# A change to a kernel

A Trainium2 kernel in raw Bass. Each change is traced through the code before it is run; then its result is given, and at the end why.

## The inputs

From the reference program:

~~~python
kernel_name = 'mk_adaln_d1_jaxref_r2_58bae6'
_drawn_inputs = setup_inputs
def setup_inputs(seed: int=0):
    np.random.seed(seed)
    _w = jnp.asarray
    def _L0_attn_setup():
        import jax, jax.numpy as jnp
        import numpy as np
        B, T, D, H = (4, 512, 512, 16)
        key = jax.random.key(seed)
        ks = jax.random.split(key, 7)
        x = jax.random.normal(ks[0], (B, T, D), dtype=jnp.float32)
        scale = 0.02
        Wq = jax.random.normal(ks[1], (D, D), dtype=jnp.float32) * scale
        Wk = jax.random.normal(ks[2], (D, D), dtype=jnp.float32) * scale
        Wv = jax.random.normal(ks[3], (D, D), dtype=jnp.float32) * scale
        bq = jax.random.normal(ks[4], (D,), dtype=jnp.float32) * scale
        bk = jax.random.normal(ks[5], (D,), dtype=jnp.float32) * scale
        bv = jax.random.normal(ks[6], (D,), dtype=jnp.float32) * scale
        temperature = jnp.ones((H, 1, 1), dtype=jnp.float32)
        return {'x': x, 'Wq': Wq, 'bq': bq, 'Wk': Wk, 'bk': bk, 'Wv': Wv, 'bv': bv, 'temperature': temperature}
    _L0_attn_in = _L0_attn_setup()
    def _L0_ffn_setup():
        import jax, jax.numpy as jnp
        import numpy as np
        CAPACITY_FACTOR = 0.5
        key = jax.random.key(seed)
        ks = jax.random.split(key, 5)
        B, S, D, F = (4, 2048, 512, 2048)
        scale_in = 1.0 / np.sqrt(D)
        scale_ff = 1.0 / np.sqrt(F)
        return {'hidden_states': jax.random.normal(ks[0], (B, S, D), dtype=jnp.float32), 'w_router': jax.random.normal(ks[1], (D,), dtype=jnp.float32) * scale_in, 'W1': jax.random.normal(ks[2], (D, F), dtype=jnp.float32) * scale_in, 'b1': jnp.zeros((F,), dtype=jnp.float32), 'W2': jax.random.normal(ks[3], (F, D), dtype=jnp.float32) * scale_ff, 'b2': jnp.zeros((D,), dtype=jnp.float32)}
    _L0_ffn_in = _L0_ffn_setup()
    _L0_c = _w((lambda *s: np.random.randn(*s).astype(np.float32) * 0.05)(8, 512))
    _L0_wmod = _w((lambda *s: np.random.randn(*s).astype(np.float32) * 0.05)(512, 6 * 512) * 512 ** (-0.5))
    _d = {'L0_attn_x': _L0_attn_in['x'], 'L0_attn_Wq': _L0_attn_in['Wq'], 'L0_attn_bq': _L0_attn_in['bq'], 'L0_attn_Wk': _L0_attn_in['Wk'], 'L0_attn_bk': _L0_attn_in['bk'], 'L0_attn_Wv': _L0_attn_in['Wv'], 'L0_attn_bv': _L0_attn_in['bv'], 'L0_attn_temperature': _L0_attn_in['temperature'], 'L0_ffn_w_router': _L0_ffn_in['w_router'], 'L0_ffn_W1': _L0_ffn_in['W1'], 'L0_ffn_b1': _L0_ffn_in['b1'], 'L0_ffn_W2': _L0_ffn_in['W2'], 'L0_ffn_b2': _L0_ffn_in['b2'], 'L0_c': _L0_c, 'L0_wmod': _L0_wmod}
    _x0 = _d['L0_attn_x']
    _d['L0_attn_x'] = jax.random.normal(jax.random.fold_in(jax.random.key(seed), 1), (8, 1024, 512), dtype=_x0.dtype)
    del _x0
    return _d
def setup_inputs(seed=0):
    import zlib
    import numpy as np
    out = dict(_drawn_inputs(seed))
    spreads = {'L0_attn_temperature': (1.0, 0.6), 'L0_ffn_b1': (0.0, 0.8), 'L0_ffn_b2': (0.0, 0.711)}
    factors = {'L0_attn_Wq': 6.634,
     'L0_attn_bq': 8.0,
     'L0_attn_Wk': 7.442,
     'L0_attn_bk': 8.0,
     'L0_attn_Wv': 7.631,
     'L0_attn_bv': 8.0}
    for name, (base, spread) in spreads.items():
        noise = np.random.default_rng([zlib.crc32(name.encode()), seed]).standard_normal(out[name].shape)
        drawn = base * np.exp(spread * noise) if base else spread * noise
        out[name] = jnp.asarray(drawn.astype(out[name].dtype))
    for name, factor in factors.items():
        out[name] = (out[name] * factor).astype(out[name].dtype)
    return out
~~~

## The kernel

This version passes the check below. Parts that the changes do not touch are left out, as marked.

~~~python
from contextlib import ExitStack
import concourse.bass as bass
from concourse import mybir
P = 128
B, T, D = 8, 1024, 512
H = 16
DH = D // H
F = 2048
KEEP = T // 2
CC = D // P
FC = F // P
HG = P // DH
TG = HG * DH * 2
SUBS = 2
PAIRS = SUBS * (T // P)
GB = T // TG
NG = B * GB
NQ = T // P
WS = 64.0
EPS = 1e-5
SLOTS = 3
PROBS = 8
BIG = 1.0e6
GATE_MIN = 0.25
# ... lines 25 to 33 left out
AHEAD = 2 * SUBS
class Ranks:
    def __init__(self, nc, ctx):
# ... lines 37 to 43 left out
        self.earlier = sb("earlier", [P, P], BF16)
        self.tok_i = sb("tok_i", [P, B * TB], I32)
        self.e_neg = sb("e_neg", [P, B * TB])
        self.tokens = sb("tokens", [P, B * TB, 2])
# ... lines 48 to 50 left out
        self.before = sb("before", [P, TB])
# ... lines 52 to 57 left out
        self.s_const = sem("s_numbers")
# ... lines 59 to 65 left out
def count_before(nc, dve, r, t, count):
    own = t * P
    if t >= 1:
        dve.wait_ge(r.s_cmp, count(COUNTS, 3 * t - 2))
        nc.vector.tensor_scalar(r.cmp_out[:, 0:own], r.srow[:, 0:own], r.s8[:, t:t + 1], 0.0, ALU.is_ge, ALU.add,
                                accum_out=r.before[:, t:t + 1]).then_inc(r.s_cmp, 1)
def count_above(nc, dve, r, t, count):
    own = t * P
    nc.vector.tensor_scalar(r.cmp_out[:, own:T], r.srow[:, own:T], r.s8[:, t:t + 1], 0.0, ALU.is_gt, ALU.add,
# ... lines 75 to 77 left out
    nc.vector.scalar_tensor_tensor(out=r.tie_out[:], in0=r.srow[:, own:own + P], scalar=r.s8[:, t:t + 1],
                                   in1=r.earlier[:], op0=ALU.is_equal, op1=ALU.mult,
                                   accum_out=r.ties[:, t:t + 1]).then_inc(r.s_cmp, 1)
def find_slots(nc, dve, r, tokens_b, count):
    dve.wait_ge(r.s_cmp, count(COUNTS, COUNTS))
    nc.vector.tensor_tensor(r.rank[:], r.above[:], r.ties[:], ALU.add).then_inc(r.s_rank, 1)
    dve.wait_ge(r.s_rank, count(RANK_STEPS, 1))
    nc.vector.tensor_tensor(r.rank[:], r.rank[:], r.before[:], ALU.add).then_inc(r.s_rank, 1)
    dve.wait_ge(r.s_rank, count(RANK_STEPS, 2))
    nc.vector.tensor_scalar(r.drop[:], r.rank[:], float(KEEP), BIG, ALU.is_ge, ALU.mult).then_inc(r.s_rank, 1)
    dve.wait_ge(r.s_rank, count(RANK_STEPS, 3))
    nc.vector.tensor_copy(r.tok8[:], tokens_b)
    nc.vector.scalar_tensor_tensor(out=r.slot[:], in0=r.rank[:], scalar=r.first[:, 0:1], in1=r.drop[:],
                                   op0=ALU.add, op1=ALU.add).then_inc(r.s_slot, 1)
    nc.vector.tensor_scalar(r.first[:], r.first[:], float(KEEP), None, ALU.add).then_inc(r.s_rank, 1)
# ... lines 93 to 97 left out
def block_phases(nc, x, w_qkv, b_qkv, temperature, w_router, w_ffn, c, w_mod, out, h_rows, mod_rows, sel_rows, score_rows, r):
# ... lines 99 to 101 left out
    W1, b1, W2, b2 = w_ffn
    out_rows = out.rearrange("b t d -> (b t) d")
    sel_b = sel_rows.rearrange("(b k s) w -> b s k w", b=B, s=P)
    x_g = x.rearrange("b (g s h d t) c -> (b g) h t d s c", g=GB, s=SUBS, h=2, t=2)
    out_g = out.rearrange("b (g s h d t) c -> (b g) h t d s c", g=GB, s=SUBS, h=2, t=2)
    h_g = h_rows.rearrange("(n s h d t) c -> n h t d s c", n=NG, s=SUBS, h=2, t=2)
    with ExitStack() as ctx:
# ... lines 109 to 114 left out
        W_LEN, H_LEN, S_LEN, KV_LEN = 2 * CC * D, 2 * CC * 2 * P, 2 * HG * 2 * D, 4 * D
# ... lines 116 to 125 left out
        temp_all = sb("temp_all", [P, H], F32)
        temp_col = sb("temp_col", [P, GB], F32)
# ... lines 128 to 133 left out
        xt = [room3[:, (i + 1) // 2, 2 * ((i + 1) % 2):2 * ((i + 1) % 2) + 2, :] for i in range(3)] + [sb("xt3", [P, SUBS, D], F32)]
        xhat = room3[:, 0, 0:2, :]
        stats1 = sb("stats1", [P, SUBS, 6], F32)
        mv1 = sb("mv1", [P, SUBS, 2], F32)
        var1 = sb("var1", [P, SUBS], F32)
        nmean1 = sb("nmean1", [P, SUBS], F32)
        rstd1 = sb("rstd1", [P, SUBS], F32)
# ... lines 141 to 144 left out
        stacks = [room2[:, 0:S_LEN].rearrange("p (k h n) -> p k h n", k=2, h=HG), sb("stacks1", [P, 2, HG, 2 * D], F16)]
        qT = [sb(f"qT{i}", [P, CC, 2 * P], F32) for i in range(2)]
        qn = sb("qn", [P, 2, 2, 2, DH], F32)
# ... lines 148 to 151 left out
        x2 = [sb(f"x2_{i}", [P, SUBS, D], F32) for i in range(2)]
        stats2 = sb("stats2", [P, SUBS, 6], F32)
        mv2 = sb("mv2", [P, SUBS, 2], F32)
        var2 = sb("var2", [P, SUBS], F32)
        nmean2 = sb("nmean2", [P, SUBS], F32)
        rstd2 = sb("rstd2", [P, SUBS], F32)
        hbuf = sb("hbuf", [P, 2, SUBS, D], F32)
        base = sb("base", [P, 2, SUBS, D], F32)
# ... lines 160 to 162 left out
        cT = sb("cT", [P, CC, DH], F32)
        first_sb = sb("first_sb", [P, D // 2], F32)
        one_row = sb("one_row", [P, 1], F32)
        mod_b = base[:, 0, 0]
        sign, size = hbuf[0:2 * DH, 0, 0], hbuf[0:2 * DH, 0, 1]
        acc = pb("acc", [P, D])
        sc = pb("sc", [P, SLOTS, 2 * D])
# ... lines 170 to 173 left out
        b1_col = sb("b1_col", [P, FC], F32)
# ... lines 175 to 191 left out
        ff2 = [sc[:, 1 + k // 2, (k % 2) * D:(k % 2 + 1) * D] for k in range(KT)]
        ff = [sc[:, 0, k * D:(k + 1) * D] for k in range(2)]
        aux = [pj[:], acc[:]]
        s_stage = [sem(f"s_stage{i}") for i in range(8)]
        s_b = sem("s_b")
# ... lines 197 to 220 left out
        s_bk = sem("s_bk")
        s_rt = sem("s_rt")
# ... lines 223 to 232 left out
        s_modst = sem("s_modst")
        s_stk = [[[sem(f"s_stk{k}{i}{s}") for s in range(SUBS)] for i in range(2)] for k in range(2)]
# ... lines 235 to 237 left out
        s_const = sem("s_const")
        s_v = sem("s_v")
        s_wsplit = sem("s_wsplit")
# ... lines 241 to 243 left out
        s_mod = sem("s_mod")
        s_modc = sem("s_modc")
        s_modv = sem("s_modv")
# ... lines 247 to 250 left out
        s_tok = sem("s_tok")
        s_temp = sem("s_temp")
        s_bias = sem("s_bias")
        v_hi = sem("v_hi")
        s_one = sem("s_one")
# ... lines 256 to 267 left out
        kv_evac = sem("kv_evac")
# ... lines 269 to 277 left out
        qn_done = sem("qn_done")
        pv_done = sem("pv_done")
        acc_free = sem("acc_free")
# ... lines 281 to 295 left out
        LATE_MODS = ((2, 0), (5, 3), (4, 1), (3, 2))
        UNITS = 2 * PAIRS
        RING = UNITS + 1
        T_AT = 20
        LAG = 4
# ... lines 301 to 307 left out
        def pair_no(b, g, p):
            return b * (GB * PAIRS) + (g * PAIRS + p + 1)
        def slot(g, v):
            return sc[:, (g * RING + v) % SLOTS, :]
        assert GB * RING % SLOTS == 0 and GB * UNITS % PROBS == 0
        ALL_PAIRS = NG * PAIRS + LAG
# ... lines 314 to 317 left out
        KEPT_FROM = (FC - CC, FC - CC - 1)
        def nth(n, per, off):
            return n * per + off
        def only(per, off):
# ... lines 322 to 328 stand in the diff
        def _(sp):
            for i in range(2):
                sp.sem_inc(s_st[i], 16)
            def load_x(i, n):
                for h2 in range(2):
                    for t in range(2):
                        at = DH * (2 * h2 + t)
                        sp.dma_start(xt[i][at:at + DH], x_g[n, h2, t]).then_inc(s_x[i], 16)
# ... lines 337 to 342 left out
            sp.dma_start(bk_stage, bk.partition_broadcast(P)).then_inc(s_bk, 16)
            sp.dma_start(temp_all[:], temperature.rearrange("h a b -> (h a b)").partition_broadcast(P)).then_inc(s_bk, 16)
# ... lines 345 to 348 left out
            with nc.allow_non_contiguous_dma(reason="512 biases, once"):
# ... lines 350 to 353 left out
            sp.dma_start(router_row[:], w_router.partition_broadcast(P)).then_inc(s_rt, 16)
            def replicate(m_par, k, split_count, heads=range(HG)):
                src, parts = ((k16, (0, 0, 1, 1)), (v16, (0, 1, 0, 1)))[k]
                sp.wait_ge(kv_split, split_count)
                for hq in heads:
                    for blk in range(P // DH):
                        sp.dma_start(stacks[m_par][DH * blk:DH * (blk + 1), k, hq, :],
                                     src[DH * hq:DH * (hq + 1), parts[blk], :]).then_inc(s_stk[k][m_par][hq // 2], 16)
            def store_rows(n, par):
                for h2 in range(2):
                    for t in range(2):
                        at = DH * (2 * h2 + t)
                        sp.dma_start(h_g[n, h2, t], hbuf[at:at + DH, par]).then_inc(s_st[par], 16)
                        sp.dma_start(out_g[n, h2, t], base[at:at + DH, par]).then_inc(s_st[par], 16)
            sp.wait_ge(s_wsplit, 4)
            replicate(0, 0, 2, range(HG // 2))
# ... lines 370 to 381 stand in the diff
                with nc.allow_non_contiguous_dma(reason="4 byte scores, a few thousand in all"):
                    sp.dma_start(score_rows[k].rearrange("(t p) -> p t", p=P), scores[:, bass.ds(k * TB + AHEAD, TB)]).then_inc(s_sc, 16)
            def load_scores(bat):
                sp.dma_start(r.srow[:], score_rows[bat].partition_broadcast(P)).then_inc(r.s_srow, 16)
            def load_kept(n):
                with nc.allow_non_contiguous_dma(reason="number and weight of 512 tokens"):
# ... lines 388 to 397 left out
                sp.dma_start(stage[:, j % 2], src).then_inc(s_stage[j], 16)
            def body(b, last):
                ahead = [number(b * GB + g + 3 if g + 3 < GB else ((b + 1) % B) * GB + (g + 3) % GB) for g in range(GB)]
                before = [number(b * GB + g - 1 if g >= 1 else ((b + B - 1) % B) * GB + GB - 1) for g in range(GB)]
# ... lines 402 to 407 stand in the diff
                        sp.wait_ge(s_sc, 16 * (B - 1))
                        load_scores(0)
                    if last and g == GB - 1:
                        load_kept(0)
# ... lines 412 to 427 left out
                    if g == 0:
                        for j in range(1, 4):
                            sp.dma_start(rows[:, j, :], mod_rows[b, j].partition_broadcast(P)).then_inc(s_rows, 16)
# ... lines 431 to 436 left out
            sp.wait_ge(pv_done, ALL_PAIRS)
            sp.dma_start(b2_row, b2.partition_broadcast(P)).then_inc(s_b, 16)
            sp.dma_start(gb_row[:, 0], mod_rows[0, 3].partition_broadcast(P)).then_inc(s_gb[0], 16)
            for j in range(4, 7):
                load_weights(j)
            for n in ORDER:
# ... lines 443 to 453 left out
                if n + 1 < B:
                    if n >= 1:
                        sp.wait_ge(s_gbb2, n)
                    sp.dma_start(gb_row[:, (n + 1) % 2], mod_rows[n + 1, 3].partition_broadcast(P)).then_inc(s_gb[(n + 1) % 2], 16)
# ... lines 458 to 463 left out
        def _(pe):
            def scores_of(b, g, p, h2):
                v = ring_at(p, h2)
                hq, i = 2 * (p // NQ) + h2, p % NQ
                pe.wait_ge(slot_free, freed(b, g, v))
                for half in range(2):
                    mm = nc.tensor.matmul(slot(g, v)[:, half * D:(half + 1) * D],
                                          stacks[g % 2][:, 0, hq, i * P:(i + 1) * P],
                                          stacks[g % 2][:, 1, hq, half * D:(half + 1) * D], start=True, stop=True)
                mm.then_inc(score_pe, 1)
            def kv_slice(par, kk, dst=pj[:], parts=False):
                w, p = (wk16, wv16)[kk // 2], kk % 2
                terms = [(cc, a, z) for cc in range(CC) for a, z in ((0, 0), (1, 0), (0, 1))]
                for t, (cc, a, z) in enumerate(terms):
                    if parts and t % 3 == 0:
                        pe.wait_ge(h_part, cc + 1)
                    mm = nc.tensor.matmul(dst, hT16[par][:, a, cc, p * P:(p + 1) * P], w[:, z, cc, :],
# ... lines 481 to 483 left out
                mm.then_inc(kv_pe, 1)
            def q_slice(par, s, dst=pj[:]):
                for ci in range(2):
                    co = 2 * s + ci
                    terms = [(cc, a, z) for cc in range(CC) for a, z in ((0, 0), (1, 0), (0, 1))]
                    for t, (cc, a, z) in enumerate(terms):
                        mm = nc.tensor.matmul(dst[:, ci * 2 * P:(ci + 1) * 2 * P],
# ... lines 491 to 494 left out
                mm.then_inc(q_pe, 1)
            def transposes(dst):
                for cc in range(CC):
                    for s in range(SUBS):
                        mm = nc.tensor.transpose(dst[:, (cc * SUBS + s) * P:(cc * SUBS + s + 1) * P],
                                                 xhat[:, s, cc * P:(cc + 1) * P], ident[:])
                mm.then_inc(t_pe, 1)
            def whole(piece):
                for _ in piece:
                    pass
            def products(p):
                i = p % NQ
                for h2 in range(2):
                    for half in range(2):
                        at = DH * (2 * h2 + half)
                        mm = nc.tensor.matmul(acc[at:at + DH, :], qn[:, (p // 2) % 2, p % 2, h2, :],
                                              probs[:, (2 * p + h2) % PROBS, half * D:(half + 1) * D],
                                              start=(i == 0), stop=(i == NQ - 1))
                return mm
            pe.wait_ge(s_id, 2)
            pe.wait_ge(s_c, 16)
            for cc in range(CC):
                mm = nc.tensor.transpose(pj[:, cc * B:(cc + 1) * B], c_sb[:, cc * P:(cc + 1) * P], ident[0:B, 0:B])
            mm.then_inc(s_ct, 1)
            def first_modulation(cc):
                pe.wait_ge(s_wa[cc], 16)
                for i in range(4):
                    mm = nc.tensor.matmul(first_ps[DH * i:DH * (i + 1), :], cT[:, cc, :], wa_stage[:, cc, i * (D // 2):(i + 1) * (D // 2)],
                                          start=(cc == 0), stop=(cc == CC - 1))
                mm.then_inc(s_mod, 1)
            def late_modulation(cc):
                pe.wait_ge(s_wb[cc], 16)
# ... lines 527 to 533 stand in the diff
                whole(kv_slice(0, kk, kv_first[kk], kk == 0))
            pe.wait_ge(s_ctc, 1)
            for cc in range(CC):
                first_modulation(cc)
            pe.wait_ge(s_first, 1)
            for k in range(2):
                mm = nc.tensor.transpose(first_t[:, k * P:(k + 1) * P], first_sb[:, k * P:(k + 1) * P], ident[:])
            mm.then_inc(s_ct, 1)
            pe.wait_ge(s_xhat, 1)
            transposes(sc[:, 2, :])
            pe.wait_ge(acc_free, 1)
            for s in range(SUBS):
                nc.tensor.matmul(acc[:], ident[:], xhat[:, s, :], start=True, stop=True)
            for kk in range(4):
                keys_or_values(kk)
            pe.wait_ge(kv_evac, 2)
            pe.wait_ge(s_wsplit, 6)
            whole(q_slice(0, 0, q_first[0]))
            whole(q_slice(0, 1, q_first[1]))
# ... lines 553 to 564 stand in the diff
                for kt in range(KT):
                    mm = nc.tensor.transpose(dst[:, kt * P:(kt + 1) * P], hs[n % 2][:, kt, cc * P:(cc + 1) * P], ident[:])
                mm.then_inc(ft_pe, 1)
            def body(b, last):
                for g in range(GB):
                    n4 = b * (GB * 4) + 4 * (g + 1)
                    n2 = b * (GB * 2) + 2 * (g + 1)
                    nxt = (g + 1) % 2
                    end = last and g == GB - 1
                    for p in range(PAIRS):
                        if p % NQ == 0:
# ... lines 576 to 585 stand in the diff
                                cc = KEPT_AT.index(p)
                                if cc == 0:
                                    pe.wait_ge(q_evac, 2 * NG)
                                else:
                                    pe.wait_ge(ft_lo, cc)
                                transpose_kept(0, cc, aux[0])
                        elif p < 12:
                            if p % 3 == 0:
# ... lines 594 to 596 left out
                                else:
                                    pe.wait_ge(kv_evac, n4 + p // 3)
# ... lines 599 to 604 left out
                        elif p % 2 == 0:
                            if p == 12:
                                pe.wait_ge(kv_evac, n4 + 4)
# ... lines 608 to 620 left out
            for p in range(PAIRS, PAIRS + LAG):
                pe.wait_ge(qn_done, B * (GB * PAIRS // 2) + (p - PAIRS) // 2 + 1)
                products(p - LAG).then_inc(pv_done, 1)
            def ff1(n, f):
# ... lines 625 to 631 left out
                for t, (cc, a, z) in enumerate(terms):
                    if f == 0 and t % 3 == 0:
                        pe.wait_ge(ft_lo, nth(n, CC, cc + 1))
                    mm = nc.tensor.matmul(ff[f % 2], w1_16[:, z, cc, f * P:(f + 1) * P], fT16[n % 2][a][:, cc, :],
                                          start=(t == 0), stop=(t == len(terms) - 1))
                mm.then_inc(ff1_pe, 1)
            def ff2_of(n, f, kts=range(KT)):
# ... lines 639 to 641 left out
                for kt in kts:
                    if n and f == 0:
                        pe.wait_ge(acc_out, nth(n - 1, KT, kt + 1))
                    for t, (a, z) in enumerate(((0, 0), (0, 1), (1, 0))):
                        mm = nc.tensor.matmul(ff2[kt], g16[:, nth(n, FC, f) % 3, a, kt * P:(kt + 1) * P], w2_16[:, z, f, :],
                                              start=(f == 0 and t == 0), stop=(f == FC - 1 and t == 2))
                    if f == FC - 1:
                        mm.then_inc(ff2_pe, 1)
            for n in ORDER:
                for f in range(FC):
# ... lines 652 to 657 left out
                    if n + 1 < B and 0 <= cc < CC:
                        if n == 0 and cc == 1:
                            pe.wait_ge(acc_free, 2 * NG + 1)
# ... lines 661 to 667 left out
        def _(act):
            act.dma_start(c_sb, c).then_inc(s_c, 16)
            act.wait_ge(s_const, 1)
            nc.scalar.activation(warm[:], warm[:], ACT.Exp).then_inc(slot_free, 1)
            act.wait_ge(s_ct, 1)
# ... lines 673 to 683 stand in the diff
                    act.wait_ge(kv_split, free)
                nc.scalar.activation(kv32[kk % 2][:], src, ACT.Identity,
                                     scale=tempw_col[:, g:g + 1] if kk < 2 else 1.0 / WS).then_inc(kv_evac, 1)
            def evac_t(src, count, parts=False):
                act.wait_ge(t_pe, count)
                for cc in range(CC):
                    a = nc.scalar.activation(hT32[:, cc, :].rearrange("q (t h d) -> q h t d", t=2, h=HG),
                                             src[:, cc * 2 * P:(cc + 1) * 2 * P].rearrange("q (h t d) -> q h t d", t=2, h=HG),
                                             ACT.Identity, bias=mod_now[:, CC + cc:CC + cc + 1], scale=mod_now[:, cc:cc + 1])
# ... lines 693 to 695 left out
            def evac_q(par, s, count, src=pj[:]):
                act.wait_ge(q_pe, count)
                for ci in range(2):
                    cc = 2 * s + ci
                    a = nc.scalar.activation(qT[par][:, cc, :], src[:, ci * 2 * P:(ci + 1) * 2 * P], ACT.Identity,
                                             bias=bq_col[:, cc:cc + 1], scale=1.0 / WS)
                a.then_inc(q_evac, 1)
            def exp_unit(b, g, p, h2, entries=1):
                u = 2 * p + h2
                act.wait_ge(max_done, unit_no(b, g, u))
                if h2 == 0:
                    act.wait_ge(pv_done, pair_no(b, g, p))
                nc.scalar.activation(probs[:, u % PROBS, :], slot(g, ring_at(p, h2)), ACT.Exp,
                                     bias=nmax[:, u % PROBS:u % PROBS + 1],
# ... lines 710 to 715 stand in the diff
            act.wait_ge(s_w[2], 16)
            act.wait_ge(s_wsplit, 4)
            nc.scalar.activation(wq16[:, 0], w_stage[2], ACT.Identity, scale=WS).then_inc(s_wsplit, 1)
            act.wait_ge(kv_split, 4)
            for blk in range(P // DH):
                act.dma_start(stacks[0][DH * blk:DH * (blk + 1), 1, 0, :], v16[0:DH, blk % 2, :]).then_inc(s_stk[1][0][0], 16)
            act.wait_ge(s_in, 2 * 16)
            for i in range(2):
# ... lines 724 to 732 stand in the diff
                act.wait_ge(s_stage[j], 16)
                if j % 2 == 0:
                    dst = w1_16[:, 0, :, k * D:(k + 1) * D]
                else:
                    dst = w2_16[:, 0, 4 * k:4 * (k + 1), :]
                nc.scalar.activation(dst, stage[:, j % 2], ACT.Identity, scale=WS).then_inc(w_hi, 1)
            def kept_high(n, cc, src):
                act.wait_ge(ft_pe, nth(n, CC, cc + 1))
                nc.scalar.activation(fT16[n % 2][0][:, cc, :], src, ACT.Identity).then_inc(ft_hi, 1)
            def body(b, last):
                for g in range(GB):
                    n4 = b * (GB * 4) + 4 * (g + 1)
# ... lines 745 to 750 stand in the diff
                        if (p == 13 or p == 15) and not end:
                            evac_q((g + 1) % 2, (p - 13) // 2, n2 + (p - 13) // 2 + 1)
                        if last and g == 1 and p == 2:
                            act.wait_ge(s_dot, 2 * (NG - 3) + 1)
                            nc.scalar.activation(r.e_neg[:, 0:LAST * TB], scores[:, AHEAD:AHEAD + LAST * TB], ACT.Exp, scale=-1.0).then_inc(s_exps, 1)
                        if end and p == 3:
                            for k in range(2):
                                for s in range(SUBS):
# ... lines 759 to 766 left out
                        if 2 * p + 2 == T_AT and not no_entry:
                            if g == 2:
                                nc.scalar.activation(mod_now[:], mod_table[:, b + 1, :], ACT.Identity).then_inc(s_now, 1)
# ... lines 770 to 778 left out
            act.wait_ge(s_b, 16)
            HIGH_AT = {2: 3, 4: 4, 6: 5, 7: 6, 9: 7}
            for n in ORDER:
                for f in range(FC):
# ... lines 783 to 786 left out
                    nc.scalar.activation(g32[:, f % 2, :], ff[f % 2], ACT.Gelu_apprx_tanh, bias=b1_col[:, f:f + 1],
# ... lines 788 to 797 left out
        def _(dve):
            nc.vector.memset(warm[:], 0.0).then_inc(s_const, 1)
            nc.vector.memset(minus_half[:], -0.5).then_inc(s_const, 1)
# ... lines 801 to 804 left out
            nc.vector.memset(one_row[:], 0.0).then_inc(s_one, 1)
            dve.wait_ge(s_one, 1)
            nc.vector.memset(one_row[2 * DH:3 * DH], 1.0).then_inc(s_one, 1)
            nc.vector.memset(rsum[:], 1.0)
            nc.vector.memset(qT[1][:], 0.0)
            nc.vector.memset(qn[:], 0.0).then_inc(qn_done, 1)
            nc.vector.memset(acc[:], 0.0).then_inc(acc_free, 1)
            dve.wait_ge(s_ce, 1)
            nc.vector.tensor_scalar(c_exp[:], c_exp[:], 1.0, None, ALU.add).then_inc(s_v, 1)
            dve.wait_ge(s_v, 1)
            nc.vector.reciprocal(c_exp[:], c_exp[:]).then_inc(s_v, 1)
            dve.wait_ge(s_v, 2)
            nc.vector.tensor_tensor(cT[:, :, 0:B], pj[:, 0:CC * B].rearrange("p (c b) -> p c b", c=CC), c_exp[:], ALU.mult).then_inc(s_ctc, 1)
# ... lines 818 to 823 left out
            def aggregate(count):
                wait_alone(s_bn1, count * 2)
                for s in range(SUBS):
                    st = nc.vector.bn_aggr(mv1[:, s, :], stats1[:, s, :])
                st.then_inc(s_agg1, 1)
            for s in range(SUBS):
# ... lines 830 to 833 left out
            for m, add in ((1, 1.0), (0, 0.0)):
                now = mod_now[:, (1 - m) * CC:(2 - m) * CC].rearrange("p (h k) -> p h k", h=2)
                last = nc.vector.tensor_scalar(now, cols[:, m, :, :, 0], add, None, ALU.add)
            last.then_inc(s_now, 1)
            for m, add in ((1, 1.0), (0, 0.0)):
                part = slice((1 - m) * CC, (2 - m) * CC)
                after = mod_table[:, B, part].rearrange("p (h k) -> p h k", h=2)
                nc.vector.tensor_scalar(after, cols[:, m, :, :, B - 1], add, None, ALU.add)
                for h in range(2):
                    table = mod_table[:, 0:B, (1 - m) * CC + 2 * h:(1 - m) * CC + 2 * h + 2].rearrange("p b k -> p k b")
                    last = nc.vector.tensor_scalar(table, cols[:, m, h, :, 0:B], add, None, ALU.add)
            last.then_inc(s_table, 1)
            def split_w(k, w16):
                dve.wait_ge(s_w[k], 16)
                nc.vector.tensor_scalar(w16[:, 0], w_stage[k], WS, None, ALU.mult).then_inc(s_wsplit, 1)
                dve.wait_ge(s_wsplit, 2 * k + 1)
                nc.vector.scalar_tensor_tensor(out=w16[:, 1], in0=w_stage[k], scalar=WS, in1=w16[:, 0],
                                               op0=ALU.mult, op1=ALU.subtract).then_inc(s_wsplit, 1)
            split_w(0, wk16)
            dve.wait_ge(s_temp, 1)
            nc.vector.tensor_scalar(tempw_col[:], temp_col[:], 1.0 / WS, None, ALU.mult).then_inc(s_bias, 1)
            for g in range(GB):
                last = nc.vector.tensor_scalar(k_bias[:, g, :], bk_stage, temp_col[:, g:g + 1], None, ALU.mult)
            last.then_inc(s_bias, 1)
            dve.wait_ge(s_xhat, 1)
            for s in range(SUBS):
# ... lines 860 to 864 left out
            def value_piece(kk):
                dve.wait_ge(kv_split, kk - 1)
                dve.wait_ge(kv_pe, kk + 1)
                dve.wait_ge(kv_evac, kk)
                nc.vector.scalar_tensor_tensor(out=kv32[kk % 2], in0=kv_first[kk], scalar=1.0 / WS, in1=v_bias[:],
                                               op0=ALU.mult, op1=ALU.add).then_inc(kv_evac, 1)
                dve.wait_ge(kv_evac, kk + 1)
                part = v16[:, :, (kk - 2) * D:(kk - 1) * D]
                nc.vector.tensor_copy(part[:, 0], kv32[kk % 2]).then_inc(v_hi, 1)
# ... lines 874 to 899 stand in the diff
                                               accum_out=scores[:, bass.ds(b * (2 * GB) + 2 * g + s + SUBS, 1)]).then_inc(s_dot, 1)
            def gated(b, g, s):
                dve.wait_ge(pv_done, pair_no(b, g, s * NQ + NQ - 1) + LAG)
                if g == 0 and s == 0:
                    dve.wait_ge(s_ga, b * 16 + 16)
                nc.vector.tensor_tensor(x2[g % 2][:, s, :], acc[:], rows[:, 0, :], ALU.mult).then_inc(acc_free, 1)
# ... lines 906 to 908 left out
            def aggregate2(b, g):
                wait_alone(s_bn2, b * (2 * GB) + 2 * (g + 1))
                for s in range(SUBS):
                    st = nc.vector.bn_aggr(mv2[:, s, :], stats2[:, s, :])
                st.then_inc(s_agg2, 1)
            def q_over_sums(b, g, quad):
                par, p = quad % 2, 2 * quad
                s, i = p // NQ, p % NQ
# ... lines 917 to 919 left out
                    dve.wait_ge(q_evac, b * (2 * GB) + 2 * (g + 1))
                dve.wait_ge(inv_done, b * (GB * PAIRS // 2) + g * (PAIRS // 2) + quad + 2)
                at = (i // CC) * P + s * 2 * DH
                nc.vector.tensor_tensor(
# ... lines 924 to 936 stand in the diff
                dve.wait_ge(s_tok, 2 * count)
                nc.vector.reciprocal(r.tokens[:, part, 1], r.e_neg[:, part]).then_inc(s_tok, 1)
            def low_part(j):
                k = j // 2
# ... lines 941 to 945 left out
                nc.vector.scalar_tensor_tensor(out=lo, in0=stage[:, j % 2], scalar=WS, in1=hi, op0=ALU.mult,
# ... lines 947 to 953 left out
            def rank_first(g, p):
# ... lines 955 to 967 left out
                if g == 1 and p == 5:
                    weights(slice(0, LAST * TB), 1)
# ... lines 970 to 973 left out
                if g == 2 and p == 4:
                    dve.wait_ge(s_tok, 3)
                    find_slots(nc, dve, r, r.tokens[:, 0:TB, :], only)
            def body(b, last):
                for g in range(GB):
                    load = not (last and g >= GB - 3)
                    end = last and g == GB - 1
                    for p in range(PAIRS):
                        row_max(b, g, p, 0)
                        if end and p == 2:
                            numbers(0)
# ... lines 985 to 997 stand in the diff
                        if p == 7:
                            aggregate2(b, g)
                        if (p == 9 or p == 13) and load:
                            if p == 9:
# ... lines 1002 to 1012 left out
                        if end and p == PAIRS - 1:
# ... lines 1014 to 1017 left out
            q_over_sums(B, -1, PAIRS // 2 - 1)
# ... lines 1019 to 1021 left out
            def count_tile(n, t):
# ... lines 1023 to 1030 left out
                if t == TB - 1:
                    find_slots(nc, dve, r, r.tokens[:, n * TB:(n + 1) * TB, :], count)
            def update_parts(n):
                par = n % 2
                if n == 0:
                    for i in range(2):
                        dve.wait_ge(s_st[i], 128 * (NG // 2 + i) + 16)
                    dve.wait_ge(s_b, 32)
                dve.wait_ge(s_gb[par], 16 * (n // 2 + 1))
                nc.vector.tensor_tensor(gb_b2[:], gb_row[:, par], b2_row, ALU.mult).then_inc(s_gbb2, 1)
                for kt in range(KT):
                    nc.vector.tensor_scalar(y[par][:, kt, :], gb_row[:, par], kept[:, par, kt, 1:2], None, ALU.mult).then_inc(y_gates, 1)
                dve.wait_ge(s_gbb2, n + 1)
                dve.wait_ge(s_gbs[par], 16 * KT * (n // 2 + 1))
                for kt in range(KT):
                    nc.vector.scalar_tensor_tensor(out=bs[par][:, kt, :], in0=gb_b2[:], scalar=kept[:, par, kt, 1:2],
                                                   in1=bs[par][:, kt, :], op0=ALU.mult, op1=ALU.add).then_inc(y_base, 1)
            def update_scaled(n, kt):
# ... lines 1049 to 1051 left out
                nc.vector.scalar_tensor_tensor(out=y[par][:, kt, :], in0=ff2[kt], scalar=1.0 / WS, in1=y[par][:, kt, :],
                                               op0=ALU.mult, op1=ALU.mult).then_inc(acc_out, 1)
            def update_added(n, kt):
# ... lines 1055 to 1057 left out
                nc.vector.tensor_tensor(y[par][:, kt, :], y[par][:, kt, :], bs[par][:, kt, :], ALU.add).then_inc(y_done, 1)
            LOW_AT = {2: 2, 4: 3, 5: 4, 7: 5, 9: 6, 10: 7}
            TILES_AT = {0: (0, 1), 1: (2, 3), 2: (4,), 3: (5, 6), 4: (7,)}
            for n in ORDER:
                for f in range(FC):
# ... lines 1063 to 1072 left out
                    if n == 0:
                        if f in LOW_AT and f <= 2:
                            low_part(LOW_AT[f])
                        if f == 5:
                            for s in range(SUBS):
# ... lines 1078 to 1083 left out
                        if f == 9:
                            dve.wait_ge(s_hm, B * (3 * GB) + 2)
                            for s in range(SUBS):
# ... lines 1087 to 1089 left out
                        if f == 12:
                            weights(slice(LAST * TB, B * TB), 2)
# ... lines 1092 to 1106 left out
        def _(pool):
# ... lines 1108 to 1111 left out
            pool.wait_ge(s_const, 2)
            nc.gpsimd.memset(scores[:], 0.0)
            nc.gpsimd.memset(r.earlier[:], 1.0).then_inc(r.s_const, 1)
            pool.wait_ge(r.s_const, 1)
            for j in range(P // DH):
                h2, t = j // 2, j % 2
                rows_j = slice(DH * j, DH * (j + 1))
                nc.gpsimd.iota(r.tok_i[rows_j], pattern=[[P, B * TB]], base=2 * DH * h2 + t, channel_multiplier=2)
                part = r.earlier[rows_j].rearrange("q (h t d) -> q h t d", h=2, t=2)
                last = nc.gpsimd.affine_select(out=part, in_=part, compare_op=ALU.is_gt, fill=0.0, base=2 * DH * h2 + t,
                                               pattern=[[-2 * DH, 2], [-1, 2], [-2, DH]], channel_multiplier=2)
            last.then_inc(r.s_const, 1)
            pool.wait_ge(r.s_const, 2)
# ... lines 1125 to 1130 left out
            def normed(dst, src, mv, var, nmean, rstd, s_agg, s_var, s_r, s_out, count):
                wait_alone(s_agg, count)
                nc.gpsimd.tensor_scalar(nmean[:], mv[:, :, 0], -1.0, None, ALU.mult)
                nc.gpsimd.tensor_scalar(var[:], mv[:, :, 1], EPS, None, ALU.add).then_inc(s_var, 1)
# ... lines 1135 to 1137 left out
                for s in range(SUBS):
                    last = nc.gpsimd.tensor_scalar(dst[:, s, :], src[:, s, :], nmean[:, s:s + 1], rstd[:, s:s + 1], ALU.add, ALU.mult)
                last.then_inc(s_out, 1)
            def split_hT(par, count, evacuated):
                wait_alone(*evacuated)
                nc.gpsimd.tensor_scalar(hT16[par][:, 0], hT32[:], 1.0, 1.0, ALU.mult, ALU.mult).then_inc(s_hi, 1)
                pool.wait_ge(s_hi, count)
                nc.gpsimd.tensor_tensor(hT16[par][:, 1], hT32[:], hT16[par][:, 0], ALU.subtract).then_inc(s_ht, 1)
            def split_kv(g, kk, count, own):
                dst = (k16, v16)[kk // 2][:, :, (kk % 2) * D:(kk % 2 + 1) * D]
                row = k_bias[:, g, :] if kk < 2 else v_bias[:]
                pool.wait_ge(kv_evac, count)
                nc.gpsimd.tensor_tensor(kv32[kk % 2][:], kv32[kk % 2][:], row, ALU.add).then_inc(kv_bias, 1)
                wait_alone(kv_bias, own)
                nc.gpsimd.tensor_scalar(dst[:, 0], kv32[kk % 2][:], 1.0, 1.0, ALU.mult, ALU.mult).then_inc(kv_hi, 1)
# ... lines 1153 to 1157 left out
            for cc in range(CC):
                pool.wait_ge(t_part, cc + 1)
                nc.gpsimd.tensor_scalar(hT16[0][:, 0, cc], hT32[:, cc], 1.0, 1.0, ALU.mult, ALU.mult).then_inc(h_hi, 1)
# ... lines 1161 to 1171 left out
            def residual(b, g):
                x2_b = x2[(g + 1) % 2]
                pool.wait_ge(acc_free, b * (GB * SUBS) + g * SUBS + 2)
                nc.gpsimd.tensor_tensor(x2_b[:], x2_b[:], xt[(g + 3) % 4][:], ALU.add).then_inc(x2_done, 1)
# ... lines 1176 to 1179 left out
            def times_row(dst, a, row, op, done):
                nc.gpsimd.tensor_tensor(dst, a, rows[:, row:row + 1, :].broadcast_to([P, SUBS, D]), op).then_inc(s_hm, 1)
                pool.wait_ge(s_hm, done)
            def h_times(b, g):
# ... lines 1184 to 1187 left out
                times_row(h, h, 1, ALU.mult, b * (3 * GB) + 3 * g + 1)
            def h_plus(b, g):
                h = hbuf[:, (g + 1) % 2]
                times_row(h, h, 2, ALU.add, b * (3 * GB) + 3 * g + 2)
            def base_times(b, g):
                par = (g + 1) % 2
                times_row(base[:, par], hbuf[:, par], 3, ALU.mult, b * (3 * GB) + 3 * g + 3)
            def base_plus(b, g):
                par = (g + 1) % 2
# ... lines 1197 to 1203 stand in the diff
                par = n % 2
                wait_alone(s_ids, n + 1)
                for kt in range(KT):
                    nc.gpsimd.indirect_dma_start(hs[par][:, kt, :], None, src,
# ... lines 1208 to 1212 left out
            def body(b, last):
                for g in range(GB):
                    n4 = b * (GB * 4) + 4 * (g + 1)
                    n3 = b * GB + g + 3
# ... lines 1217 to 1222 stand in the diff
                        normed_x((g + 2) % 4, n3)
                    behind_qn(b, g, 1)
                    if end:
                        gather_h(0, h_rows[0:T])
# ... lines 1227 to 1259 left out
            wait_alone(pv_done, ALL_PAIRS)
# ... lines 1261 to 1287 left out
def bass_adaln_block(nc, x, Wq, bq, Wk, bk, Wv, bv, temperature, w_router, W1, b1, W2, b2, c, wmod, out):
    h_rows = nc.dram_tensor("h_rows", (B * T, D), F32, kind="Internal").ap()
    mod_rows = nc.dram_tensor("mod_rows", (B, 4, D), F32, kind="Internal").ap()
    sel_rows = nc.dram_tensor("sel_rows", (B * KEEP, 2), F32, kind="Internal").ap()
    score_rows = nc.dram_tensor("score_rows", (B, T), F32, kind="Internal").ap()
    with ExitStack() as ctx:
        r = Ranks(nc, ctx)
        block_phases(nc, x, (Wq, Wk, Wv), (bq, bk, bv), temperature, w_router, (W1, b1, W2, b2), c, wmod, out, h_rows, mod_rows,
# ... lines 1296 to 1313 left out
~~~

## The check

Each version is built for the chip and then run in the instruction-level simulator with its race detector on. The run must end, and the outputs must be finite and agree with the reference within bounds. A version can fail by a data race, a semaphore race, a deadlock, NaN or inf, wrong values, a read of memory that it has not written, or a refusal by the build. The simulator fills memory that was never written with NaN and refuses most reads of bytes that still belong to an earlier tile. The race detector takes semaphore waits and drains, with what follows from them, as order. Queue order serves between TensorE's matmuls and transposes, except in the row-tile case below; on another engine it does not order a compute instruction's write after an earlier compute instruction's read, whatever the distance. It also counts as data races, when nothing orders them, two engines on one PSUM bank and 32-partition quadrant, reads included; two matmuls from different row tiles of one tiling mode into one bank and quadrant; and two Pool instructions in which different Q7 cores both read or both write the same 16 partitions, the cores being counted from each operand's start partition. A wait on an engine's compute instruction covers its earlier compute instructions. Most reads of SBUF or PSUM bytes last written under another tensor's name are refused, padding included.

## Change 1, to the kernel above

~~~diff
--- before.py
+++ after.py
@@ -322,7 +322,7 @@
             return off
         first_ps = sc[:, 0, 0:D // 2]
         first_t = sc[:, 0, D:D + 2 * P]
-        late_ps = sc[:, 1, 0:D]
+        late_ps = acc[:]
         kv_first = [pj[:], sc[:, 1, D:2 * D], sc[:, 0, 0:D], acc[:]]
         q_first = [pj[:], sc[:, 1, D:2 * D]]
         @block.sync
@@ -370,12 +370,13 @@
             replicate(0, 1, 4, range(1, HG // 2))
             replicate(0, 0, 2, range(HG // 2, HG))
             replicate(0, 1, 4, range(HG // 2, HG))
-            sp.wait_ge(s_modv, 1)
-            for i, (_, row) in enumerate(LATE_MODS):
-                sp.dma_start(mod_rows[:, row], mod_b[DH * i:DH * i + B]).then_inc(s_modst, 16)
-            with nc.allow_non_contiguous_dma(reason="2048 biases, once"):
-                sp.dma_start(b1_col[:], b1.rearrange("(f p) -> p f", p=P)).then_inc(s_b, 16)
-            sp.wait_ge(s_modst, 4 * 16)
+            def store_modulation():
+                sp.wait_ge(s_modv, 1)
+                for i, (_, row) in enumerate(LATE_MODS):
+                    sp.dma_start(mod_rows[:, row], mod_b[DH * i:DH * i + B]).then_inc(s_modst, 16)
+                with nc.allow_non_contiguous_dma(reason="2048 biases, once"):
+                    sp.dma_start(b1_col[:], b1.rearrange("(f p) -> p f", p=P)).then_inc(s_b, 16)
+                sp.wait_ge(s_modst, 4 * 16)
             def number(e):
                 return e if isinstance(e, int) else sp.snap(e)
             def store_scores(k):
@@ -402,6 +403,8 @@
                 batch_before = number((b + B - 1) % B)
                 for g in range(GB):
                     if g == 0:
+                        if b == 0:
+                            store_modulation()
                         sp.wait_ge(acc_free, b * (GB * SUBS) + 2)
                         sp.dma_start(rows[:, 0, :], mod_rows[b, 0].partition_broadcast(P)).then_inc(s_ga, 16)
                     if last and g == 0:
@@ -527,7 +530,7 @@
                 for i, (j, _) in enumerate(LATE_MODS):
                     mm = nc.tensor.matmul(late_ps[DH * i:DH * (i + 1), :], cT[:, cc, :], wb_stage[cc][:, (j - 2) * D:(j - 1) * D],
                                           start=(cc == 0), stop=(cc == CC - 1))
-                mm.then_inc(s_mod, 1)
+                return mm
             def keys_or_values(kk):
                 if kk % 2 == 0:
                     pe.wait_ge(s_wsplit, 2 + kk)
@@ -553,12 +556,7 @@
             pe.wait_ge(t_part, CC)
             pe.wait_ge(s_xhat, 2)
             transposes(sc[:, 2, :])
-            for cc in range(CC):
-                late_modulation(cc)
             pe.wait_ge(s_table, 1)
-            pe.wait_ge(qn_done, 1)
-            pe.wait_ge(kv_evac, 4)
-            products(NQ)
             def transpose_kept(n, cc, dst):
                 if cc == 0:
                     pe.wait_ge(s_gh[n % 2], 16 * KT * (n // 2 + 1))
@@ -576,10 +574,18 @@
                             for k in range(2):
                                 pe.wait_ge(s_stk[k][g % 2][p // NQ], stk_count(b, g))
                         scores_of(b, g, p, 0)
-                        pe.wait_ge(qn_done, b * (GB * PAIRS // 2) + g * (PAIRS // 2) + p // 2 + 1)
-                        if p in (LAG, LAG + NQ):
-                            pe.wait_ge(acc_free, b * (GB * SUBS) + g * SUBS + (p - LAG) // NQ + 2)
-                        products((p - LAG) % PAIRS).then_inc(pv_done, 1)
+                        if b == 0 and g == 0 and p < LAG:
+                            if p == 0:
+                                pe.wait_ge(kv_evac, 4)
+                                pe.wait_ge(acc_free, 1)
+                            late_modulation(p).then_inc(pv_done, 1)
+                        else:
+                            if b == 0 and g == 0 and p == LAG:
+                                pe.wait_ge(s_modc, 1)
+                            pe.wait_ge(qn_done, b * (GB * PAIRS // 2) + g * (PAIRS // 2) + p // 2 + 1)
+                            if p in (LAG, LAG + NQ):
+                                pe.wait_ge(acc_free, b * (GB * SUBS) + g * SUBS + (p - LAG) // NQ + 2)
+                            products((p - LAG) % PAIRS).then_inc(pv_done, 1)
                         scores_of(b, g, p, 1)
                         if end:
                             if p in KEPT_AT:
@@ -673,11 +679,6 @@
             nc.scalar.activation(c_exp[:], pj[:, 0:CC * B].rearrange("p (c b) -> p c b", c=CC), ACT.Exp, scale=-1.0).then_inc(s_ce, 1)
             act.wait_ge(s_mod, CC)
             nc.scalar.activation(first_sb[:], first_ps, ACT.Identity).then_inc(s_first, 1)
-            act.wait_ge(s_bk, 2 * 16)
-            for hq in range(HG):
-                part = slice(DH * hq, DH * (hq + 1))
-                a = nc.scalar.activation(temp_col[part], temp_all[part].rearrange("p (g q) -> p q g", q=HG)[:, hq], ACT.Identity)
-            a.then_inc(s_temp, 1)
             def evac_kv(g, kk, count, free, src=pj[:]):
                 act.wait_ge(kv_pe, count)
                 if free is not None:
@@ -710,6 +711,11 @@
                                      accum_out=rsum[:, (u // 4) % 2, u % 4:u % 4 + 1]).then_inc(slot_free, entries)
             act.wait_ge(s_now, 1)
             evac_t(sc[:, 2, :], 1, parts=True)
+            act.wait_ge(s_bk, 2 * 16)
+            for hq in range(HG):
+                part = slice(DH * hq, DH * (hq + 1))
+                a = nc.scalar.activation(temp_col[part], temp_all[part].rearrange("p (g q) -> p q g", q=HG)[:, hq], ACT.Identity)
+            a.then_inc(s_temp, 1)
             act.wait_ge(s_bias, 2)
             for kk in range(2):
                 evac_kv(0, kk, kk + 1, None, kv_first[kk])
@@ -724,9 +730,6 @@
                 evac_q(0, i, i + 1, q_first[i])
             act.wait_ge(s_ht, 1)
             evac_t(sc[:, 2, :], 2).then_inc(t_evac, 1)
-            act.wait_ge(s_mod, 2 * CC)
-            act.wait_ge(s_one, 2)
-            nc.scalar.activation(mod_b, late_ps, ACT.Identity, bias=one_row[:, 0:1]).then_inc(s_modc, 1)
             nc.scalar.activation(warm[:], warm[:], ACT.Identity).then_inc(slot_free, SLOTS - 1)
             def high_part(j):
                 k = j // 2
@@ -745,6 +748,10 @@
                     n2 = b * (GB * 2) + 2 * (g + 1)
                     end = last and g == GB - 1
                     for p in range(PAIRS):
+                        if b == 0 and g == 0 and p == LAG - 1:
+                            act.wait_ge(pv_done, LAG)
+                            act.wait_ge(s_one, 2)
+                            nc.scalar.activation(mod_b, late_ps, ACT.Identity, bias=one_row[:, 0:1]).then_inc(s_modc, 1)
                         exp_unit(b, g, p, 0)
                         if p < 12 and p % 3 == 2 and not end:
                             evac_kv((g + 1) % GB, p // 3, n4 + p // 3 + 1, n4 + p // 3 - 1)
@@ -874,26 +881,28 @@
                 dve.wait_ge(v_hi, kk - 1)
                 dve.wait_ge(kv_split, kk)
                 nc.vector.tensor_tensor(part[:, 1], kv32[kk % 2], part[:, 0], ALU.subtract).then_inc(kv_split, 1)
-            value_piece(2)
             dve.wait_ge(s_wsplit, 5)
             nc.vector.scalar_tensor_tensor(out=wq16[:, 1], in0=w_stage[2], scalar=WS, in1=wq16[:, 0],
                                            op0=ALU.mult, op1=ALU.subtract).then_inc(s_wsplit, 1)
+            value_piece(2)
             value_piece(3)
             def row_max(b, g, p, h2):
                 u = 2 * p + h2
                 dve.wait_ge(score_pe, unit_no(b, g, u))
                 nc.vector.tensor_reduce(nmax[:, u % PROBS:u % PROBS + 1], slot(g, ring_at(p, h2)), AX.X, ALU.max,
                                         negate=True).then_inc(max_done, 1)
-            dve.wait_ge(s_wsplit, 6)
-            dve.wait_ge(s_modc, 1)
-            gates = mod_b[0:2 * DH]
-            nc.vector.tensor_scalar(sign, gates, 0.0, 2.0, ALU.is_ge, ALU.mult).then_inc(s_v, 1)
-            nc.vector.scalar_tensor_tensor(out=size, in0=gates, scalar=-1.0, in1=gates, op0=ALU.mult, op1=ALU.max).then_inc(s_v, 1)
-            dve.wait_ge(s_v, 4)
-            nc.vector.tensor_scalar(sign, sign, -1.0, None, ALU.add).then_inc(s_v, 1)
-            dve.wait_ge(s_v, 5)
-            nc.vector.scalar_tensor_tensor(out=gates, in0=size, scalar=GATE_MIN, in1=sign,
-                                           op0=ALU.max, op1=ALU.mult).then_inc(s_modv, 1)
+            def clamp_gates(step):
+                gates = mod_b[0:2 * DH]
+                if step == 0:
+                    dve.wait_ge(s_modc, 1)
+                    nc.vector.tensor_scalar(sign, gates, 0.0, 2.0, ALU.is_ge, ALU.mult).then_inc(s_v, 1)
+                    nc.vector.scalar_tensor_tensor(out=size, in0=gates, scalar=-1.0, in1=gates, op0=ALU.mult, op1=ALU.max).then_inc(s_v, 1)
+                else:
+                    dve.wait_ge(s_v, 4)
+                    nc.vector.tensor_scalar(sign, sign, -1.0, None, ALU.add).then_inc(s_v, 1)
+                    dve.wait_ge(s_v, 5)
+                    nc.vector.scalar_tensor_tensor(out=gates, in0=size, scalar=GATE_MIN, in1=sign,
+                                                   op0=ALU.max, op1=ALU.mult).then_inc(s_modv, 1)
             def dot_router(s, b, g):
                 nc.vector.scalar_tensor_tensor(out=dot_out[:, s], in0=hbuf[:, (g + 1) % 2, s, :], scalar=1.0, in1=router_row[:],
                                                op0=ALU.mult, op1=ALU.mult,
@@ -924,13 +933,13 @@
                     qn[:, par], qT[g % 2][:, i % CC:i % CC + 2, at:at + 2 * DH].rearrange("p c (h j) -> p c h j", j=DH),
                     rinv[:, par, :].rearrange("p (c h) -> p c h", c=2).unsqueeze(3).broadcast_to([P, 2, 2, DH]),
                     ALU.mult).then_inc(qn_done, 1)
+            dve.wait_ge(r.s_const, 2)
+            nc.vector.tensor_copy(r.tokens[:, :, 0], r.tok_i[:]).then_inc(s_tok, 1)
+            dve.wait_ge(s_wsplit, 6)
             dve.wait_ge(s_xhat, 2)
             for s in range(SUBS):
                 stats_of_x(2, s, 64)
             aggregate(3)
-            dve.wait_ge(s_rt, 16)
-            dve.wait_ge(r.s_const, 2)
-            nc.vector.tensor_copy(r.tokens[:, :, 0], r.tok_i[:]).then_inc(s_tok, 1)
             def weights(part, count):
                 dve.wait_ge(s_exps, count)
                 nc.vector.tensor_scalar(r.e_neg[:, part], r.e_neg[:, part], 1.0, None, ALU.add).then_inc(s_tok, 1)
@@ -985,13 +994,19 @@
                         if end and p - 2 in KEPT_AT[:CC - 1]:
                             kept_low(0, KEPT_AT.index(p - 2), aux[0])
                         if p == 3:
+                            if b == 0 and g == 0:
+                                dve.wait_ge(s_modc, 1)
                             gated(b, g - 1, 1)
                         if p == 11:
                             gated(b, g, 0)
                         row_max(b, g, p, 1)
+                        if b == 0 and g == 0 and p in (4, 5):
+                            clamp_gates(p - 4)
                         if p % 2 == 0:
                             q_over_sums(b, g - (p == 0), (p // 2 - 1) % (PAIRS // 2))
                         if p == 1:
+                            if b == 0 and g == 0:
+                                dve.wait_ge(s_rt, 16)
                             dot_router(1, b, g - 1)
                         if p == 5 or p == 7:
                             stats_of_x2(b, g, (p - 5) // 2)
@@ -1197,7 +1212,6 @@
                 nc.gpsimd.tensor_tensor(base[:, par], base[:, par], x2[par][:], ALU.add).then_inc(post_done, 1)
             def behind_qn(b, g, j):
                 wait_alone(qn_done, b * (GB * PAIRS // 2) + g * (PAIRS // 2) + j + 2)
-            pool.wait_ge(s_modst, 4 * 16)
             for k in range(2):
                 pool.wait_ge(s_stk[k][0][1], 128)
             def gather_h(n, src):
@@ -1217,6 +1231,8 @@
                     nxt = (g + 1) % GB
                     prep = not (last and g >= GB - 2)
                     end = last and g == GB - 1
+                    if b == 0 and g == 1:
+                        pool.wait_ge(s_modst, 4 * 16)
                     behind_qn(b, g, 0)
                     if prep:
                         pool.wait_ge(t_pe, b * GB + g + 2)
~~~

### Trace

1. Hunks in order.
- `late_ps` moves from `sc[:, 1, 0:D]` to `acc[:]`, one 2 KiB bank.
- SP wraps the modulation stores, the `b1_col` load and the `s_modst` wait in `store_modulation()`, called at b=0, g=0.
- `late_modulation` returns its matmul and no longer increments `s_mod`.
- PE drops the late modulation, `qn_done`/`kv_evac` waits and `products(NQ)` before the body. At b=0, g=0, p<4 late modulation takes the place of products and increments `pv_done`; p=4 waits `s_modc`.
- ACT moves the `temp_col` copies behind the first `evac_t`, and the `mod_b` copy to p=3 of the first group.
- DVE computes `wq16[:, 1]` before `value_piece(2)`; the gate clamp becomes `clamp_gates` at p=4, 5; `s_rt` and token waits move; `gated` at p=3 waits `s_modc`.
- Pool's `s_modst` wait moves to b=0, g=1.

2. Does `b == 0` select one trip? `number` tests `isinstance(e, int)`, so some calls pass an int and some may pass a register value. The call sites of `body` are left out on all five engines. The guards need a call with the integer 0; no printed line refutes one. This remains an unseen condition.

3. Bank `acc` before the new matmuls. `kv_first[3]` is `acc[:]`, read by `value_piece(3)`, whose first instruction makes `kv_evac` 4. At p=0 PE has `pe.wait_ge(kv_evac, 4)` and `pe.wait_ge(acc_free, 1)` before `late_modulation(0)`. The DVE read and the memset are both ordered.

4. Accumulation in `acc`. For cc=0 each i writes 32 partitions, one quadrant, with `start=True`; cc=1..3 add; cc=3 stops. The PSUM page says `start` clears the bank only in the quadrants written, so the four groups do not disturb each other. Scores interleaved at p=0..3 go to `sc`, other banks. K is 128 rows throughout, so no row tiles differ.

5. Readers of `acc`. `late_modulation(3)` makes `pv_done` 4. ACT at p=3 waits `pv_done` 4 and reads `late_ps`, incrementing `s_modc`. DVE's `gated(0, -1, 1)` has threshold pair_no(0,-1,15)+4 = 0+4, and now also waits `s_modc` 1, so it does not collide with ACT in the bank. PE at p=4 waits `s_modc` 1 and `acc_free` 2, the memset plus this `gated`, before `products(0)`, which starts afresh. Every pair of engines on the bank is ordered.

6. Without the early `kv_evac` wait, `scores_of(0,0,0,0)` comes first and writes `sc[:, 0]`, where `kv_first[2]` lay. PE first waits `s_stk[1][0][0]`; those DMAs are issued after `kv_split` 4, by SP's `replicate(0, 1, 4, ...)` and ACT's `act.wait_ge(kv_split, 4)`. `value_piece(3)` ends in that increment, so the read of `sc[:, 0]` is complete. The `sc[:, 1]` and `sc[:, 2]` evacuations on ACT precede the `warm` increment of two in `slot_free`. The order survives.

7. Does removing `products(NQ)` leave a needed zero? Only the dummy `gated` for group -1 used that sum. It now gets finite modulation values. SP's `before` sends group -1 to group 31, whose rows are rewritten by the final groups, and its scores fall in the first AHEAD columns. Garbage there was already meant to be discarded.

8. Counts on `pv_done`. The first four increments now come from late modulation, at p=0..3, one each as before. `exp_unit` needs p+1: at p=0 it needs 1, at p=3 it needs 4, at p=15 it needs 16. `ALL_PAIRS` is unchanged. For p=4 `qn_done` must be 3: memset, DVE p=0, DVE p=2. That write is quad 0, which `products(0)` reads.

9. Possible deadlock around p=3..5. PE's score u=6 needs only earlier exp units, so it reaches `late_modulation(3)`; ACT then has 4, does `mod_b`, then exp of u=6. DVE at p=3 gets `s_modc`, runs `gated`; PE at p=4 gets both waits. `clamp_gates(0)` follows row_max of u=9, and that score follows `products(0)`. SP blocks on `s_modv` until DVE p=5; the `s_ga` load is needed only at p=11, and SP's old `acc_free` 2 already held it until p=3. Nothing printed before p=5 depends on an SP step behind the block.

10. `size` is `hbuf[0:64, 0, 1]`, and DVE's `dot_router(1, 0, -1)` at p=1 reads `hbuf[:, 0, 1]`. Is the later DVE write at p=4 ordered after that read? DVE queue order is not enough. The u=4 row_max follows the dot and increments `max_done`; ACT waits for u=4 before p=3's `mod_b`, and DVE waits `s_modc`. A wait on row_max covers the earlier dot, so the chain closes it. The dot now runs before `size` is written; `size` only covered 64 partitions, so the full-width read at p=1 already needed an earlier fill of the other 64, whose line is left out.

11. `mod_b` is `base[:, 0, 0]`. At g=0 Pool uses parity (0+1)%2 = 1 for both `hbuf` and `base`. The final store counts, NG//2 for parity 0 and one more for parity 1, agree with parity 1 at the first group. At g=1 Pool touches parity 0 only after `s_modst` 64, which follows `s_modv`. The SP DMAs wait for `s_modv`, which covers ACT's partitions through `s_modc`. The overwrite is held.

12. Clamp semaphores: `s_v` is 2 from the setup, then 3 and 4 in step 0, 5 in step 1. The waits at 4 and 5 match, and `size` has finished reading `gates` before `gates` is written.

13. Setup reorderings. `temp_col` needs `s_bk` only; DVE sends `s_now` before it waits `s_temp`, so `evac_t` cannot block it. The `wq16` low part waits `s_wsplit` 5, from ACT after two key evacuations that do not need `value_piece(2)`; `s_wsplit` 4 must come from the left-out second split. PE's `q_slice` waits 6 as before. The `s_rt` wait stands before the first `dot_router`.

14. Where is `wb_stage`? Its declaration is left out, and PE now reads it during p=0..3. SP loads behind `store_modulation`, `gated`, and Pool work behind `acc_free` 2 all come after the reads; only earlier writers such as `probs`, `qn` or `xhat` could touch it, and no line shows such sharing. Left-out waits for `s_mod` 8 cannot be ruled out either.

15. Weighing: every printed hazard closes. The riskiest new access is the three-engine use of `acc` at p=3 and 4, closed by DVE's and PE's `s_modc` waits. The unseen points include the call of `body` with 0 and the place of `wb_stage`. The forecast is that the version passes.

Verdict before the run: it passes the check (chance of passing: 73 in 100).

### Result

The version passed the check. It also gave the right result on a Trainium2 chip.

## Why change 1 passed

A near version failed with a data race:

~~~text
PsumBankConflict: PSUM bank conflict (core 0): Activation READ(acc) and the earlier DVE READ(acc) both use PSUM bank 0, partitions 0-31, and nothing orders them: the earlier instruction is DVE instruction #65 and engine Activation is only synchronized with DVE instructions through #61.
Prior Instruction I-18745 : DVE TensorTensor wait:S[pv_done]>=4 out=[dt.float32@x2_1_set+512:[[1024, 128], [1, 512]]] in=[dt.float32@acc_set:[[512, 128], [1, 512]], dt.float32@rows_set:[[2048, 128], [1, 512]]] op=AluOpType.mult  update:S[acc_free]++1
[cut]
~~~

From that version to this one:

~~~diff
--- before.py
+++ after.py
@@ -995,4 +995,6 @@
                             kept_low(0, KEPT_AT.index(p - 2), aux[0])
                         if p == 3:
+                            if b == 0 and g == 0:
+                                dve.wait_ge(s_modc, 1)
                             gated(b, g - 1, 1)
                         if p == 11:
~~~

The tightest place is bank `acc` at p=3 of the first group. `late_modulation(3)` raises `pv_done` to 4. On that same value ACT reads the bank (`act.wait_ge(pv_done, LAG)`, then the `mod_b` activation over `late_ps`), and so does DVE: `gated(0, -1, 1)` waits for pair_no 0 plus LAG, which is 4.

The two reads do not conflict as data, yet the check counts two engines on one PSUM bank and quadrant as a race, reads included. The PSUM page says the same of the chip: ScalarE and VectorE reads of one bank and quadrant collide.

`dve.wait_ge(s_modc, 1)` before that `gated` puts the DVE read behind the ACT read. The near version lacks exactly this wait. Its message names an Activation read of `acc` and the DVE `TensorTensor` I-18745, which waits `S[pv_done]>=4`, reads `acc` and increments `acc_free`: that is `gated`. Activation was synchronized with DVE only through #61, and the read is #65.

PE's next write to the bank, `products(0)`, waits for `s_modc` 1 and for `acc_free` 2, which that `gated` supplies.

The trace in hindsight. Step 5 decided it: it found that `pv_done` 4 releases both readers and that `s_modc` separates them. The `gated` threshold in step 5 recounts to 4, as in the message; step 8's `qn_done` 3 and step 12's `s_v` 4 and 5 also recount. Steps 2, 10, 11 and 14 rested partly on left-out lines: how `body` is called, what fills the rest of `hbuf`, which Pool helper calls run in the first group, where `wb_stage` lies, and whether a wait for `s_mod` 8 remained. The pass settles these for the simulator, and the right result on a chip agrees.

To carry over. When a PSUM result is moved into a bank that another engine already reads, check whether one semaphore value releases both readers: ScalarE and VectorE reading one bank and quadrant need a wait between them, even though neither writes.
